# A change to a kernel

A Trainium2 kernel in raw Bass. Each change is traced through the code before it is run; then its result is given, and at the end why.

## The inputs

From the reference program:

~~~python
kernel_name = 'mk_xattn_ffn_d1_seqx_r8_0d9b15'
~~~

The reference program's inputs, by name, type and shape:

~~~text
x: float32 [32, 128, 128]
ctx_1024: float32 [32, 128, 128]
L0_xattn_Wq: float32 [128, 128]
L0_xattn_bq: float32 [128]
L0_xattn_Wk: float32 [128, 128]
L0_xattn_bk: float32 [128]
L0_xattn_Wv: float32 [128, 128]
L0_xattn_bv: float32 [128]
L0_xattn_Wo: float32 [128, 128]
L0_xattn_bo: float32 [128]
L0_ffn_Wr: float32 [128, 8]
L0_ffn_br: float32 [8]
L0_ffn_W1: float32 [8, 128, 512]
L0_ffn_b1: float32 [8, 512]
L0_ffn_W2: float32 [8, 512, 256]
L0_ffn_b2: float32 [8, 256]
L0_ffn_W3: float32 [8, 256, 128]
L0_ffn_b3: float32 [8, 128]
~~~

## The kernel

This version passes the check below. Parts that the changes do not touch are left out, as marked.

~~~python
import concourse.bass as bass
from concourse import mybir
from contextlib import ExitStack
F32 = mybir.dt.float32
F32R = mybir.dt.float32r
BF16 = mybir.dt.bfloat16
I32 = mybir.dt.int32
ALU = mybir.AluOpType
ACT = mybir.ActivationFunctionType
AX = mybir.AxisListType
P = 128
D = 128
NB = 32
NH = 16
DH = 8
NG = 4
NJ = 4
PAIRS = NB // 2
T = 2 * P
NE = 8
D1, D2 = 4 * D, 2 * D
EPS = 1e-5
SCALE = DH ** -0.5
TOKENS = NB * P
REGION = TOKENS + P
ROW = 2 * D + 1
NT = NB + NE - 1
WB = NE * REGION
NU = 3
NG6 = 2 * NU
WA = D1 + 2 * D + 6
C_ID, C_LT, C_ONE, C_MASK, C_FIRST, C_REGION, C_TRI, C_JT = 0, P, 2 * P, 3 * P, 3 * P + 4, 3 * P + 12, 3 * P + 20, 3 * P + 84
C_HALF = C_JT + NT
C_TOK = C_HALF + 2
C_ALL = C_TOK + NB
def build(nc, x, ctxT, wqT, wkT, wvT, woT, bqk, bv, bo, wr, br, wa, w2, b3, cst, tok, out):
    scratch = nc.dram_tensor("scratch", (WB + P, ROW), F32, kind="Internal").ap()
    ctx = ExitStack()
    with ctx:
        def sb(name, shape, dt=F32, where=ctx):
            return where.enter_context(nc.sbuf_tensor(name, shape, dt))
        def sem(name):
            return ctx.enter_context(nc.semaphore(name))
        C = sb("C", [P, C_ALL])
        Tok = sb("Tok", [P, NB], I32)
        LtOne = sb("LtOne", [P, 2, P], BF16)
        WqkT = sb("WqkT", [P, 2, D])
# ... lines 48 to 57 left out
        X = sb("X", [P, NB, D])
# ... lines 59 to 79 left out
        padrow = sb("padrow", [P, NE], I32)
        PadTile = sb("PadTile", [P, ROW])
        with ExitStack() as att:
            ctxs = sb("ctxs", [P, 2, T], where=att)
            xnT = sb("xnT", [P, T], where=att)
            HL = sb("HL", [P, 4, T], where=att)
            HLm = sb("HLm", [P, 3, NJ, T], where=att)
            Qst = sb("Qst", [P, 2, NG, T], where=att)
            Kbd = sb("Kbd", [P, 2, NG, NJ, T], where=att)
            Kst = sb("Kst", [P, 2, NG, T], where=att)
            Qbd = sb("Qbd", [P, 2, NG, NJ, T], where=att)
            Vst = sb("Vst", [P, 2, 2, 8, DH, 4], where=att)
            shiftT = sb("shiftT", [2 * NH, P], where=att)
            Ex = sb("Ex", [P, NG, NJ * P], where=att)
            OTs = sb("OTs", [P, 4 * P], where=att)
            On = sb("On", [P, D], where=att)
            OT = sb("OT", [P, P], where=att)
            x2T = sb("x2T", [P, T], where=att)
        with ExitStack() as ffn:
            cnt = sb("cnt", [P, NE], where=ffn)
# ... lines 100 to 109 left out
            G = sb("G", [P, 2 * NU, ROW], where=ffn)
            GT = sb("GT", [P, NU, P], where=ffn)
# ... lines 112 to 115 left out
            XB = sb("XB", [P, NU, D], where=ffn)
            OUT = sb("OUT", [P, NU, D], where=ffn)
        ps = [ctx.enter_context(nc.psum_tensor(f"bank{k}", [P, 512], F32)) for k in range(8)]
        psT, psS, psO, psD, psA, psM = ps[0:2], ps[2:4], ps[4], ps[5], ps[6], ps[7]
        ps1, ps2, psY, psX = ps[0:4], ps[4:6], ps[6], ps[7]
        S = {}
        for name in """x_in ctx_in0 ctx_in1 wqk_in wv_in wo_in small_in w_in tok_in
                const_zero lt_ready bd_zero
                ln_stats ln_rstd xn_ready xnT_ps xnT_sb v_ps v_sb qk_ps hi_ready lo_ready masked masked_act
                s_in kst_in qbd_in s_ps max_done shT_ps shT_sb shift_in
                st_ps exp_done pv_ps ot_sb d_ps on_ready e_ps oT_sb f_ps bias_added x2_ready x2n_ready
                ln2_stats ln2_rstd numbered x2T_ps x2T_sb lg_ps onehot_ready rk_ps pos_ready scattered
                c_ln c_shift c_norm c_ln2 c_lg0 c_lg c_pos c_tab base_ready
                tables pad_in passed
                g_ps g_sb w_ready l1_ps h1_ready l2_ps h2_ready l3_ps xb_ready y_ready""".split():
            S[name] = sem(name)
        for g in range(NG6):
            S[f"g_in{g}"] = sem(f"g_in{g}")
            S[f"stored{g}"] = sem(f"stored{g}")
        def apart(eng):
            eng.sem_inc(S["passed"], 1)
        TOTAL = {"x_in": 32}
        for names, total in (("xn_ready xnT_ps xnT_sb v_ps v_sb qk_ps lo_ready masked ln_stats ln_rstd", PAIRS),
                             ("ln2_stats ln2_rstd numbered x2n_ready x2T_ps x2T_sb lg_ps onehot_ready rk_ps pos_ready", PAIRS),
                             ("hi_ready", 2 * PAIRS), ("masked_act", 3 * PAIRS), ("bias_added c_lg0", PAIRS), ("s_in", 32 * PAIRS),
                             ("kst_in qbd_in", 48 * PAIRS), ("shift_in scattered", 16 * NB), ("s_ps st_ps exp_done max_done", 4 * NB),
                             ("c_shift pv_ps", 2 * NB), ("c_pos", 4 * PAIRS),
                             ("shT_ps shT_sb ot_sb d_ps on_ready e_ps oT_sb f_ps x2_ready", NB)):
            for name in names.split():
                TOTAL[name] = total
        def W(eng, name, value):
            if isinstance(value, int):
                value = min(value, TOTAL.get(name, value))
                if value <= 0:
                    return
            eng.wait_ge(S[name], value)
            if not isinstance(value, int) and eng in (nc.sync, nc.gpsimd):
                apart(eng)
        class Chain:
            def __init__(self, eng, name, turn, per):
                self.eng, self.name, self.base, self.per, self.k = eng, name, turn * per, per, 0
            def did(self, ins):
                self.k += 1
                assert self.k <= self.per, self.name
                ins.then_inc(S[self.name], 1)
            def again(self, alone=False):
                value = self.base + self.k
                self.eng.wait_ge(S[self.name], value)
                if alone and not isinstance(value, int):
                    apart(self.eng)
        FIRST, LAST = -3, PAIRS + 1
        def turns_of(eng, first, stop, by):
            return eng.Fori(first, stop - by + 1, by)
        def all_steps(eng, step):
            for i in range(FIRST, 3):
                step(i, i % 2)
            with turns_of(eng, 3, PAIRS - 3, 2) as i:
                step(i, 1)
                step(i + 1, 0)
            for i in range(PAIRS - 3, LAST + 1):
                step(i, i % 2)
        def on(i, shift, lo=0, hi=PAIRS):
            return not isinstance(i, int) or lo <= i + shift < hi
        def moved(eng, name, m, c):
            eng.wait_ge(S[f"{name}{c % NG6}"], 16 * (m + c // NG6 + 1))
            if not isinstance(m, int) and eng in (nc.sync, nc.gpsimd):
                apart(eng)
        def column(table, m, c):
            return table[0:1, c:c + 1] if isinstance(m, int) else table[0:1, bass.ds(NG6 * m + c, 1)]
        def all_tiles(eng, step, head, tail):
            for c in range(head):
                step(0, c)
            with eng.Fori(0, (NT - head - tail) // NG6) as m:
                for c in range(head, head + NG6):
                    step(m, c)
            for c in range(NT - tail, NT):
                step(0, c)
        block = ctx.enter_context(nc.Block())
        @block.sync
        def _(sp):
            sp.dma_start(X[:, 0:4, :], x[:, 0:4, :]).then_inc(S["x_in"], 16)
            sp.dma_start(C[:], cst).then_inc(S["small_in"], 16)
            sp.dma_start(WqkT[:, 0, :], wqT).then_inc(S["wqk_in"], 16)
            sp.dma_start(WqkT[:, 1, :], wkT).then_inc(S["wqk_in"], 16)
# ... lines 200 to 206 left out
            sp.dma_start(Tok[:], tok).then_inc(S["tok_in"], 16)
            sp.dma_start(X[:, 4:NB, :], x[:, 4:NB, :]).then_inc(S["x_in"], 16)
            def step(i, par):
                for k in range(2):
                    n = 2 * i + k
                    if not isinstance(i, int) or 0 <= n + 1 < NB:
                        b, kk = (par + k) % 2, 1 - k
                        W(sp, "shT_sb", n + 2)
                        W(sp, "st_ps", 4 * (n - 2))
                        sp.dma_start(Qbd[96:98, b, :, :, kk * P:(kk + 1) * P].rearrange("r g j t -> r (g j) t"),
                                     shiftT[:, :]).then_inc(S["shift_in"], 16)
                    if k == 0 and on(i, 3):
                        W(sp, "qk_ps", i + 2)
                        W(sp, "v_ps", i + 2)
                        sp.dma_start(ctxs[:, (par + 1) % 2, :], ctxT[:, (i + 3) * T:(i + 4) * T] if isinstance(i, int)
                                     else ctxT[:, bass.ds((i + 3) * T, T)]).then_inc(S[f"ctx_in{(par + 1) % 2}"], 16)
                    if k == 1 and on(i, 2):
                        W(sp, "masked", i + 3)
                        W(sp, "masked_act", 3 * (i + 3))
                        W(sp, "s_ps", 8 * (i + 1))
                        if isinstance(i, int) and i == -2:
                            sp.wait_ge(S["bd_zero"], 5)
                        sp.dma_start(Qst[0:32, par, :, :], HL[:, 0, :]).then_inc(S["s_in"], 16)
                        sp.dma_start(Kbd[0:32, par, :, :, :].rearrange("r g j t -> r g (j t)"),
                                     HLm[:, 2, :, :].rearrange("p j t -> p (j t)")).then_inc(S["s_in"], 16)
                        W(sp, "st_ps", 8 * (i + 1))
                        for s, part in enumerate((2, 3, 2)):
                            sp.dma_start(Kst[32 * s:32 * s + 32, par, :, :], HL[:, part, :]).then_inc(S["kst_in"], 16)
                        for s, part in enumerate((0, 0, 1)):
                            sp.dma_start(Qbd[32 * s:32 * s + 32, par, :, :, :].rearrange("r g j t -> r g (j t)"),
                                         HLm[:, part, :, :].rearrange("p j t -> p (j t)")).then_inc(S["qbd_in"], 16)
                if not isinstance(i, int):
                    return
                if i == -2:
                    sp.dma_start(WAll[:], wa).then_inc(S["w_in"], 16)
                    sp.dma_start(B3[:], b3).then_inc(S["w_in"], 16)
                if i == -1:
                    sp.dma_start(W2All[:], w2).then_inc(S["w_in"], 16)
# ... lines 245 to 248 left out
            for e in range(NE):
                r = sp.value_load(padrow[0:1, e:e + 1], min_val=0, max_val=WB - P)
                sp.dma_start(scratch[bass.ds(r, P), :], PadTile[:]).then_inc(S["pad_in"], 16)
            sp.wait_ge(S["scattered"], 16 * NB)
            sp.wait_ge(S["pad_in"], 16 * (NE + 1))
            sp.wait_ge(S["tables"], 3)
            def tile(m, c):
                if c >= NG6:
                    moved(sp, "stored", m, c - NG6)
                r = sp.value_load(column(trow_i, m, c), min_val=0, max_val=WB)
                sp.dma_start(G[:, c % NG6, :], scratch[bass.ds(r, P), :]).then_inc(S[f"g_in{c % NG6}"], 16)
# ... lines 260 to 263 left out
        def _(pe):
            mm = nc.tensor.matmul
            def a_transpose(i):
                W(pe, "xn_ready", i + 4)
                W(pe, "v_sb", i + 2)
                W(pe, "c_pos", 4 * (i - 1))
                for k in range(2):
                    ins = nc.tensor.transpose(psA[:, k * P:(k + 1) * P], xn[:, k, :], ident)
                ins.then_inc(S["xnT_ps"], 1)
            def ctx_here(p, par):
                W(pe, f"ctx_in{par}", 8 * p + 16 - 8 * par)
            def a_qk(i, par):
                ctx_here(i + 2, par)
                W(pe, "xnT_sb", i + 3)
                W(pe, "x2T_sb", i - 1)
                mm(psA[:, 0:T], WqkT[:, 0, :], xnT[:], start=True, stop=True)
                mm(psA[:, T:2 * T], WqkT[:, 1, :], ctxs[:, par, :], start=True, stop=True).then_inc(S["qk_ps"], 1)
            def a_values(i, par):
                ctx_here(i + 1, (par + 1) % 2)
                W(pe, "lo_ready", i + 3)
                W(pe, "x2T_sb", i - 1)
                W(pe, "xnT_sb", i + 3)
                for k in range(2):
                    ins = mm(psA[:, k * P:(k + 1) * P], ctxs[:, (par + 1) % 2, k * P:(k + 1) * P], WvT[:],
                             start=True, stop=True)
                return ins
            def scores(n, b, k, j):
                if j == 0 and k == 0:
                    W(pe, "s_in", 32 * (n // 2 + 1) if isinstance(n, int) else 16 * n + 32)
                W(pe, "max_done", 4 * n + j - 1)
                mm(psS[j % 2][:, :], Qst[:, b, j, k * P:(k + 1) * P].bitcast(F32R),
                   Kbd[:, b, j, :, k * P:(k + 1) * P].bitcast(F32R), start=True, stop=True).then_inc(S["s_ps"], 1)
            def scores_t(n, b, k, g):
                if g == 0:
                    if k == 0:
                        W(pe, "kst_in", 48 * (n // 2 + 1) if isinstance(n, int) else 24 * n + 48)
                        W(pe, "qbd_in", 48 * (n // 2 + 1) if isinstance(n, int) else 24 * n + 48)
                    W(pe, "shift_in", 16 * (n + 1))
                W(pe, "exp_done", 4 * n + g - 1)
                mm(psT[g % 2][:, :], Kst[:, b, g, k * P:(k + 1) * P].bitcast(F32R),
                   Qbd[:, b, g, :, k * P:(k + 1) * P].bitcast(F32R), start=True, stop=True).then_inc(S["st_ps"], 1)
            def weighted(n, b, k, rd):
                W(pe, "exp_done", 4 * n + 2 * rd + 2)
                if rd == 0:
                    W(pe, "ot_sb", n)
                for c in range(4):
                    u = 4 * rd + c
                    ins = mm(psO[32 * c:32 * c + 32, rd * T:(rd + 1) * T],
                             Vst[:, b, k, u, :, :].rearrange("p d j -> p (d j)"),
                             Ex[:, u // 2, (u % 2) * T:(u % 2 + 1) * T], start=True, stop=True,
                             tile_position=(0, 32 * c))
                ins.then_inc(S["pv_ps"], 1)
            def out_t(n):
                W(pe, "ot_sb", n + 1)
                W(pe, "oT_sb", n)
                for rd in range(2):
                    for j in range(2):
                        ins = nc.tensor.transpose(psD[:, j * T + rd * P:j * T + (rd + 1) * P],
                                                  OTs[:, rd * T + j * P:rd * T + (j + 1) * P], ident)
                ins.then_inc(S["d_ps"], 1)
            def step(i, par):
                for k in range(2):
                    n = 2 * i + k
                    b1 = (par + 1) % 2
                    exists = lambda s: not isinstance(i, int) or 0 <= n + s < NB
                    if exists(0):
                        scores_t(n, par, k, 0)
                        scores_t(n, par, k, 1)
                    if exists(-2):
                        W(pe, "oT_sb", n - 1)
                        W(pe, "shT_sb", n + 1)
                        mm(psM[:, 256:384], OT[:], WoT[:], start=True, stop=True).then_inc(S["f_ps"], 1)
                    if exists(2):
                        scores(n + 2, b1, k, 0)
                        scores(n + 2, b1, k, 1)
                    if k == 0 and on(i, -2):
                        W(pe, "x2T_sb", i - 1)
                        W(pe, "x2_ready", n - 1)
                        for kk in range(2):
                            ins = mm(psM[:, 384 + kk * NE:384 + (kk + 1) * NE], x2T[:, kk * P:(kk + 1) * P], Wr[:],
                                     start=True, stop=True)
                        ins.then_inc(S["lg_ps"], 1)
                    if k == 0 and on(i, 2):
                        a_qk(i, par)
                    if exists(1):
                        W(pe, "c_shift", 2 * (n + 2))
                        W(pe, "x2_ready", n - 1)
                        if k == 0:
                            W(pe, "c_lg0", i - 1)
                        nc.tensor.transpose(psM[0:2 * NH, 0:P], shift[:], ident).then_inc(S["shT_ps"], 1)
                    if exists(-1):
                        out_t(n - 1)
                    if exists(0):
                        weighted(n, par, k, 0)
                        scores_t(n, par, k, 2)
                        scores_t(n, par, k, 3)
                    if exists(2):
                        scores(n + 2, b1, k, 2)
                        scores(n + 2, b1, k, 3)
                    if k == 0 and on(i, 1):
                        a_values(i, par).then_inc(S["v_ps"], 1)
                    if k == 0 and on(i, -2):
                        W(pe, "onehot_ready", i - 1)
                        if not on(i, 1):
                            W(pe, "x2T_sb", i - 1)
                        lt, one = LtOne[:, 0, :], LtOne[:, 1, :]
                        mm(psA[:, 256:264], lt, onehot[:, 0, :], start=True, stop=True)
                        mm(psA[:, 264:272], lt, onehot[:, 1, :], start=True, stop=False)
                        mm(psA[:, 264:272], one, onehot[:, 0, :], start=False, stop=True)
                        mm(psA[:, 272:280], one, onehot[:, 0, :], start=True, stop=False)
                        mm(psA[:, 272:280], one, onehot[:, 1, :], start=False, stop=True).then_inc(S["rk_ps"], 1)
                    if k == 1 and on(i, 3):
                        a_transpose(i)
# ... lines 377 to 381 left out
                    if k == 1 and on(i, -1):
# ... lines 383 to 386 left out
                        for kk in range(2):
                            ins = nc.tensor.transpose(psA[:, kk * P:(kk + 1) * P], Row[:, b1, kk, D:2 * D], ident)
                        ins.then_inc(S["x2T_ps"], 1)
            pe.wait_ge(S["small_in"], 16)
            pe.wait_ge(S["wqk_in"], 48)
            pe.wait_ge(S["wv_in"], 32)
            pe.wait_ge(S["wo_in"], 64)
            pe.wait_ge(S["lt_ready"], 1)
            pe.wait_ge(S["bd_zero"], 5)
            all_steps(pe, step)
            pe.wait_ge(S["c_pos"], 4 * PAIRS)
            def load(m, c):
                moved(pe, "g_in", m, c)
                W(pe, "g_sb", NG6 * m + c)
                nc.tensor.transpose(psX[:, 0:P], G[:, c % NG6, D:2 * D], ident).then_inc(S["g_ps"], 1)
            def layer1(m, c):
                t, u, b = NG6 * m + c, c % NU, c % 2
                pe.wait_ge(S["g_sb"], t + 1)
                pe.wait_ge(S["w_ready"], t + 1)
                if c >= 2:
                    pe.wait_ge(S["h1_ready"], 4 * (t - 1))
                for f in range(4):
                    ins = mm(ps1[2 * b + f // 2][:, (f % 2) * P:(f % 2 + 1) * P], Ws[:, u, f * P:(f + 1) * P],
                             GT[:, u, :], start=True, stop=True)
                    if f % 2:
                        ins.then_inc(S["l1_ps"], 1)
            def layer2(m, c):
                t, u = NG6 * m + c, c % NU
                for h in range(2):
                    if c >= 1:
                        pe.wait_ge(S["h2_ready"], 2 * (t - 1) + h + 1)
                    for f in range(4):
                        if h == 0:
                            pe.wait_ge(S["h1_ready"], 4 * t + f + 1)
                        ins = mm(ps2[h][:, 0:P], W2s[:, u, f * D2 + h * P:f * D2 + (h + 1) * P],
                                 H1[:, u, f, :], start=(f == 0), stop=(f == 3))
                    ins.then_inc(S["l2_ps"], 1)
            def layer3(m, c):
                t, u = NG6 * m + c, c % NU
                W(pe, "y_ready", t)
                for h in range(2):
                    pe.wait_ge(S["h2_ready"], 2 * t + h + 1)
                    ins = mm(psY[:, 0:D], H2[:, u, h, :], Ws[:, u, D1 + h * D:D1 + (h + 1) * D],
                             start=(h == 0), stop=(h == 1))
                ins.then_inc(S["l3_ps"], 1)
            def turn(m, c):
                layer1(m, c)
                if c >= 2:
                    layer3(m, c - 2)
                if c + 1 < NT:
                    load(m, c + 1)
                if c >= 1:
                    layer2(m, c - 1)
# ... lines 440 to 445 left out
        def _(act):
            A = nc.scalar.activation
            def exponentials(n, g):
                W(act, "st_ps", 4 * n + g + 1)
                W(act, "pv_ps", 2 * (n - 1) + g // 2 + 1)
                A(Ex[:, g, :], psT[g % 2][:, :], ACT.Exp, scale=SCALE).then_inc(S["exp_done"], 1)
            def masks(i, first, stop):
                W(act, "lo_ready", i + 3)
                W(act, "qbd_in", 48 * (i + 2))
                for j in range(first, stop):
                    nc.scalar.mul(HLm[:, :, j, :], HL[:, 0:3, :],
                                  C[:, C_MASK + j:C_MASK + j + 1]).then_inc(S["masked_act"], 1)
            def step(i, par):
                for k in range(2):
                    n = 2 * i + k
                    b1 = (par + 1) % 2
                    exists = lambda s: not isinstance(i, int) or 0 <= n + s < NB
                    if exists(-1):
                        W(act, "pv_ps", 2 * n)
                        W(act, "d_ps", n - 1)
                        nc.scalar.copy(OTs[:], psO[:, :]).then_inc(S["ot_sb"], 1)
                    if exists(0):
                        exponentials(n, 0)
                        exponentials(n, 1)
                    if k == 0 and on(i, 2):
                        W(act, "qk_ps", i + 3)
                        W(act, "kst_in", 48 * (i + 2))
                        W(act, "s_in", 32 * (i + 2))
                        W(act, "masked", i + 2)
                        for q in range(2):
                            A(HL[:, 2 * q, :].bitcast(F32R), psA[:, q * T:(q + 1) * T], ACT.Identity,
                              bias=Bqk[:, q:q + 1]).then_inc(S["hi_ready"], 1)
                    if exists(1):
                        W(act, "shT_ps", n + 2)
                        W(act, "shift_in", 16 * (n + 1))
                        nc.scalar.copy(shiftT[:], psM[0:2 * NH, 0:P]).then_inc(S["shT_sb"], 1)
                    if k == 1 and on(i, 2):
                        masks(i, 3, 4)
                    if exists(0):
                        exponentials(n, 2)
                        exponentials(n, 3)
                    if k == 1 and on(i, 3):
                        W(act, "xnT_ps", i + 4)
                        W(act, "qk_ps", i + 3)
                        nc.scalar.copy(xnT[:], psA[:, 0:T]).then_inc(S["xnT_sb"], 1)
                    if k == 0 and on(i, 2):
                        masks(i, 1, 2)
                    if exists(-1):
                        W(act, "e_ps", n)
                        W(act, "f_ps", n - 1)
                        nc.scalar.copy(OT[:], psD[:, 0:P]).then_inc(S["oT_sb"], 1)
                    if k == 0 and on(i, 2):
                        masks(i, 2, 3)
                    if k == 1 and on(i, -1):
                        W(act, "x2T_ps", i)
                        W(act, "lg_ps", i - 1)
                        nc.scalar.copy(x2T[:], psA[:, 0:T]).then_inc(S["x2T_sb"], 1)
            act.wait_ge(S["small_in"], 16)
            act.wait_ge(S["wqk_in"], 48)
            all_steps(act, step)
            def transposed(m, c):
                t, u = NG6 * m + c, c % NU
                act.wait_ge(S["g_ps"], t + 1)
                if c >= NU:
                    act.wait_ge(S["l1_ps"], 2 * (t - NU + 1))
                nc.scalar.copy(GT[:, u, :], psX[:, 0:P]).then_inc(S["g_sb"], 1)
            def hidden1(m, c):
                t, u, b = NG6 * m + c, c % NU, c % 2
                for f in range(4):
                    if f % 2 == 0:
                        act.wait_ge(S["l1_ps"], 2 * t + f // 2 + 1)
                    if f == 0 and c >= NU:
                        act.wait_ge(S["l2_ps"], 2 * (t - NU + 1))
                    A(H1[:, u, f, :], ps1[2 * b + f // 2][:, (f % 2) * P:(f % 2 + 1) * P], ACT.Gelu,
                      bias=Ws[:, u, D1 + 2 * D + f:D1 + 2 * D + f + 1]).then_inc(S["h1_ready"], 1)
            def hidden2(m, c):
                t, u = NG6 * m + c, c % NU
                for h in range(2):
                    act.wait_ge(S["l2_ps"], 2 * t + h + 1)
                    if h == 0 and c >= NU:
                        act.wait_ge(S["l3_ps"], t - NU + 1)
                    A(H2[:, u, h, :], ps2[h][:, 0:P], ACT.Gelu,
                      bias=Ws[:, u, D1 + 2 * D + 4 + h:D1 + 2 * D + 5 + h]).then_inc(S["h2_ready"], 1)
            def turn(m, c):
                hidden1(m, c)
                if c + 1 < NT:
                    transposed(m, c + 1)
                if c >= 1:
                    hidden2(m, c - 1)
            act.wait_ge(S["tables"], 3)
            transposed(0, 0)
            all_tiles(act, turn, NU, NG6)
            hidden2(0, NT - 1)
        @block.vector
        def _(dve):
            V = nc.vector
            V.memset(Vst[:], 1.0).then_inc(S["bd_zero"], 1)
            V.memset(Kst[96:P, :, :, :], 1.0).then_inc(S["bd_zero"], 1)
            V.memset(Qbd[96:P, :, :, :, :], 0.0).then_inc(S["bd_zero"], 1)
            dve.wait_ge(S["small_in"], 16)
            V.tensor_copy(LtOne[:].rearrange("p a b -> p (a b)"), C[:, C_LT:C_LT + 2 * P]).then_inc(S["lt_ready"], 1)
            V.tensor_copy(base[:], C[:, C_REGION:C_REGION + NE]).then_inc(S["base_ready"], 1)
            dve.wait_ge(S["wqk_in"], 48)
            dve.wait_ge(S["wv_in"], 32)
            dve.wait_ge(S["wo_in"], 64)
            dve.wait_ge(S["bd_zero"], 5)
            def maxima(n, j):
                W(dve, "s_ps", 4 * n + j + 1)
                W(dve, "c_shift", 2 * n)
                V.tensor_reduce(negmax[:, 4 * j:4 * j + 4], psS[j % 2][:, :].rearrange("p (a b) -> p a b", b=P),
                                axis=AX.X, op=ALU.max, negate=True).then_inc(S["max_done"], 1)
            def token(m):
                return X[:, m, :] if isinstance(m, int) else X[:, bass.ds(m, 1), :].rearrange("p a b -> p (a b)")
            def slot(i, par, k):
                n = 2 * i + k
                b1 = (par + 1) % 2
                exists = lambda s: not isinstance(i, int) or 0 <= n + s < NB
                residual, nextmax, outputs = exists(-2), exists(2), exists(-1)
# ... lines 564 to 575 left out
                if residual:
                    W(dve, "f_ps", n - 1)
                    W(dve, "bias_added", i)
                    W(dve, "scattered", 32 * (i - 2))
                    V.tensor_tensor(x2, psM[:, 256:384], token(n - 2), op=ALU.add).then_inc(S["x2_ready"], 1)
                if values:
                    W(dve, "v_ps", i + 2)
                    W(dve, "rk_ps", i - 1)
                    W(dve, "pv_ps", 4 * i)
                    V.tensor_tensor(Vst[:, b1, :, :, :, 0:2].rearrange("p b u d j -> p b (u d) j"),
                                    psA[:, 0:T].rearrange("p (b c j) -> p b c j", b=2, j=2),
                                    Bv[:].rearrange("p (c j) -> p c j", j=2).unsqueeze(1).to_broadcast([P, 2, 64, 2]),
                                    op=ALU.add).then_inc(S["v_sb"], 1)
                if k == 1 and norm:
                    W(dve, "ln_rstd", p + 1)
# ... lines 591 to 597 left out
                if router:
                    W(dve, "lg_ps", q + 1)
                    V.tensor_tensor(logit[:], psM[:, 384:400].rearrange("p (k e) -> p k e", e=NE), both(Br[:]),
                                    op=ALU.add).then_inc(S["c_lg0"], 1)
                if residual:
                    dve.wait_ge(S["x2_ready"], n - 1)
# ... lines 604 to 633 left out
                if residual and k == 1:
                    ln2.again()
                    V.tensor_scalar(mv2[:, :, 1], mv2[:, :, 1], EPS, None, op0=ALU.add).then_inc(S["ln2_stats"], 1)
                if outputs:
                    nrm.again()
# ... lines 639 to 680 left out
                if k == 0 and norm:
                    ln.again()
                    V.tensor_scalar(mv[:, :, 1], mv[:, :, 1], EPS, None, op0=ALU.add).then_inc(S["ln_stats"], 1)
                if router:
                    W(dve, "rk_ps", q + 1)
# ... lines 686 to 695 left out
            def step(i, par):
                for k in range(2):
                    slot(i, par, k)
            all_steps(dve, step)
            tab = Chain(dve, "c_tab", 0, 13)
            def link(ins):
                tab.did(ins)
                tab.again()
# ... lines 704 to 718 left out
            link(V.scalar_tensor_tensor(tdone[:], texp[:], float(REGION), tdone[:], op0=ALU.mult, op1=ALU.add))
            V.tensor_scalar(wexp_i[:], texp[:], float(NE - 1), None, op0=ALU.min).then_inc(S["tables"], 1)
            V.tensor_scalar(trow_i[:], tdone[:], float(WB), None, op0=ALU.min).then_inc(S["tables"], 1)
            dve.wait_ge(S["tables"], 3)
            dve.wait_ge(S["w_in"], 48)
            def copy_weights(m, c):
                e = dve.value_load(column(wexp_i, m, c), min_val=0, max_val=NE - 1)
                if c >= NU:
                    dve.wait_ge(S["l3_ps"], NG6 * m + c - NU + 1)
                V.tensor_copy(Ws[:, c % NU, :], WAll[:, bass.ds(e, 1), :].rearrange("p a b -> p (a b)"))
                V.tensor_copy(W2s[:, c % NU, :], W2All[:, bass.ds(e, 1), :].rearrange("p a b -> p (a b)")
                              ).then_inc(S["w_ready"], 1)
            def result(m, c):
                t, u = NG6 * m + c, c % NU
                dve.wait_ge(S["l3_ps"], t + 1)
                dve.wait_ge(S["xb_ready"], t + 1)
                if c >= NU:
                    moved(dve, "stored", m, c - NU)
                V.tensor_tensor(OUT[:, u, :], psY[:, 0:D], XB[:, u, :], op=ALU.add).then_inc(S["y_ready"], 1)
            def turn(m, c):
                if c >= NU:
                    result(m, c - NU)
                copy_weights(m, c)
            all_tiles(dve, turn, NG6, NU)
            for c in range(NT - NU, NT):
                result(0, c)
        @block.gpsimd
        def _(pool):
            G_ = nc.gpsimd
            G_.memset(Qst[:], 0.0).then_inc(S["bd_zero"], 1)
            G_.memset(Kbd[:], 0.0).then_inc(S["bd_zero"], 1)
            G_.memset(PadTile[:], 0.0).then_inc(S["const_zero"], 1)
            pool.wait_ge(S["const_zero"], 1)
            G_.memset(PadTile[:, 2 * D:ROW].bitcast(I32), TOKENS).then_inc(S["const_zero"], 1)
            pool.wait_ge(S["small_in"], 16)
            pool.wait_ge(S["wo_in"], 64)
            pool.wait_ge(S["tok_in"], 16)
            pool.wait_ge(S["x_in"], 32)
            half = C[:, C_HALF:C_HALF + 2]
            def step(i, par):
                b1 = (par + 1) % 2
                if on(i, 2):
                    p = i + 2
                    W(pool, "xn_ready", p + 1)
                    for kk in range(2):
                        m = 2 * p + kk
                        src = X[:, m, :] if isinstance(m, int) else X[:, bass.ds(m, 1), :].rearrange("p a b -> p (a b)")
                        ins = G_.tensor_tensor(src, src, Bo[:], op=ALU.add)
                    ins.then_inc(S["bias_added"], 1)
                    W(pool, "lo_ready", i + 3)
                    W(pool, "qbd_in", 48 * (i + 2))
                    W(pool, "s_in", 32 * (i + 2))
                    G_.tensor_scalar(HLm[:, :, 0, :], HL[:, 0:3, :], C[:, C_MASK:C_MASK + 1], 0.0,
                                     op0=ALU.mult, op1=ALU.add).then_inc(S["masked"], 1)
                if on(i, 3):
                    W(pool, "ln_stats", i + 4)
                    W(pool, "xn_ready", i + 3)
                    G_.tensor_tensor(rstd[:], mv[:, :, 1], half, op=ALU.pow).then_inc(S["ln_rstd"], 1)
                if on(i, -2):
                    W(pool, "pos_ready", i - 1)
                    W(pool, "x2n_ready", i - 1)
                    W(pool, "numbered", i - 1)
                    W(pool, "x2T_ps", i - 1)
                    for kk in range(2):
                        G_.indirect_dma_start(
                            out=scratch, out_offset=bass.IndirectOffsetOnAxis(ap=pos[:, par, kk:kk + 1], axis=0),
                            in_=Row[:, par, kk, :], in_offset=None).then_inc(S["scattered"], 16)
                if on(i, -1):
                    q = i - 1
                    W(pool, "scattered", 32 * (i - 2))
                    for kk in range(2):
                        m = 2 * q + kk
                        srct = Tok[:, m:m + 1] if isinstance(m, int) else Tok[:, bass.ds(m, 1)]
                        ins = G_.tensor_copy(Row[:, b1, kk, 2 * D:ROW].bitcast(I32), srct)
                    ins.then_inc(S["numbered"], 1)
                    W(pool, "ln2_stats", i)
                    W(pool, "x2n_ready", q)
                    G_.tensor_tensor(rstd2[:], mv2[:, :, 1], half, op=ALU.pow).then_inc(S["ln2_rstd"], 1)
            all_steps(pool, step)
            W(pool, "tables", 3)
            pool.wait_ge(S["w_in"], 48)
            def residual(m, c):
                e = pool.value_load(column(wexp_i, m, c), min_val=0, max_val=NE - 1)
                moved(pool, "g_in", m, c)
                if c >= NU:
                    W(pool, "y_ready", NG6 * m + c - NU + 1)
                G_.tensor_tensor(XB[:, c % NU, :], G[:, c % NG6, 0:D],
                                 B3[:, bass.ds(e, 1), :].rearrange("p a b -> p (a b)"),
                                 op=ALU.add).then_inc(S["xb_ready"], 1)
            def store(m, c):
                W(pool, "y_ready", NG6 * m + c + 1)
                G_.indirect_dma_start(
                    out=out,
                    out_offset=bass.IndirectOffsetOnAxis(ap=G[:, c % NG6, 2 * D:ROW].bitcast(I32), axis=0),
                    in_=OUT[:, c % NU, :], in_offset=None, bounds_check=TOKENS - 1, oob_is_err=False
                ).then_inc(S[f"stored{c % NG6}"], 16)
            def turn(m, c):
                if c >= NU:
                    store(m, c - NU)
                residual(m, c)
# ... lines 819 to 823 left out
def kernel(**inputs):
# ... lines 825 to 838 left out
    w3 = a["L0_ffn_W3"].reshape(NE, 2, P, D).transpose(2, 0, 1, 3).reshape(P, NE, 2 * D)
    b1 = a["L0_ffn_b1"].reshape(NE, 4, P).transpose(2, 0, 1)
    b2 = a["L0_ffn_b2"].reshape(NE, 2, P).transpose(2, 0, 1)
    w2 = a["L0_ffn_W2"].reshape(NE, 4, P, D2).transpose(2, 0, 1, 3).reshape(P, NE, 4 * D2)
    p = np.arange(P)
    cst = np.zeros((P, C_ALL), f)
    cst[:, C_ID:C_ID + P] = np.eye(P)
    cst[:, C_LT:C_LT + P] = p[:, None] < p[None, :]
    cst[:, C_ONE:C_ONE + P] = 1
    cst[:, C_MASK:C_MASK + NJ] = ((p[:, None] >> 2) & 3) == np.arange(NJ)
    cst[:, C_FIRST:C_FIRST + NE] = NE - np.arange(NE)
    cst[:, C_REGION:C_REGION + NE] = REGION * np.arange(NE)
    cst[:, C_TRI:C_TRI + 64] = (np.arange(NE)[None, :] <= np.arange(NE)[:, None]).reshape(1, 64)
    cst[:, C_JT:C_JT + NT] = np.arange(NT)
    cst[:, C_HALF:C_HALF + 2] = -0.5
    arrays = {
        "x": a["x"].transpose(1, 0, 2),
# ... lines 856 to 873 left out
    aps = {k: nc.dram_tensor(f"in_{k}", v.shape, mybir.dt.from_np(v.dtype), kind="ExternalInput").ap()
           for k, v in arrays.items()}
    out = nc.dram_tensor("out", (TOKENS, D), F32, kind="ExternalOutput").ap()
# ... lines 877 to 880 left out
~~~

## The check

Each version is built for the chip and then run in the instruction-level simulator with its race detector on. The run must end, and the outputs must be finite and agree with the reference within bounds. A version can fail by a data race, a semaphore race, a deadlock, NaN or inf, wrong values, a read of memory that it has not written, or a refusal by the build. The simulator fills memory that was never written with NaN and refuses most reads of bytes that still belong to an earlier tile.

## Change 1, to the kernel above

~~~diff
--- before.py
+++ after.py
@@ -32,7 +32,8 @@
 C_ID, C_LT, C_ONE, C_MASK, C_FIRST, C_REGION, C_TRI, C_JT = 0, P, 2 * P, 3 * P, 3 * P + 4, 3 * P + 12, 3 * P + 20, 3 * P + 84
 C_HALF = C_JT + NT
 C_TOK = C_HALF + 2
-C_ALL = C_TOK + NB
+C_GROUP = C_TOK + NB
+C_ALL = C_GROUP + NG
 def build(nc, x, ctxT, wqT, wkT, wvT, woT, bqk, bv, bo, wr, br, wa, w2, b3, cst, tok, out):
     scratch = nc.dram_tensor("scratch", (WB + P, ROW), F32, kind="Internal").ap()
     ctx = ExitStack()
@@ -83,9 +84,8 @@
             ctxs = sb("ctxs", [P, 2, T], where=att)
             xnT = sb("xnT", [P, T], where=att)
             HL = sb("HL", [P, 4, T], where=att)
-            HLm = sb("HLm", [P, 3, NJ, T], where=att)
-            Qst = sb("Qst", [P, 2, NG, T], where=att)
-            Kbd = sb("Kbd", [P, 2, NG, NJ, T], where=att)
+            HLm = sb("HLm", [P, 2, 3, NJ, T], where=att)
+            Hg = sb("Hg", [P, 2, NG, T], where=att)
             Kst = sb("Kst", [P, 2, NG, T], where=att)
             Qbd = sb("Qbd", [P, 2, NG, NJ, T], where=att)
             Vst = sb("Vst", [P, 2, 2, 8, DH, 4], where=att)
@@ -122,7 +122,7 @@
         for name in """x_in ctx_in0 ctx_in1 wqk_in wv_in wo_in small_in w_in tok_in
                 const_zero lt_ready bd_zero
                 ln_stats ln_rstd xn_ready xnT_ps xnT_sb v_ps v_sb qk_ps hi_ready lo_ready masked masked_act
-                s_in kst_in qbd_in s_ps max_done shT_ps shT_sb shift_in
+                kst_in qbd_in s_ps max_done shT_ps shT_sb shift_in
                 st_ps exp_done pv_ps ot_sb d_ps on_ready e_ps oT_sb f_ps bias_added x2_ready x2n_ready
                 ln2_stats ln2_rstd numbered x2T_ps x2T_sb lg_ps onehot_ready rk_ps pos_ready scattered
                 c_ln c_shift c_norm c_ln2 c_lg0 c_lg c_pos c_tab base_ready
@@ -137,7 +137,7 @@
         TOTAL = {"x_in": 32}
         for names, total in (("xn_ready xnT_ps xnT_sb v_ps v_sb qk_ps lo_ready masked ln_stats ln_rstd", PAIRS),
                              ("ln2_stats ln2_rstd numbered x2n_ready x2T_ps x2T_sb lg_ps onehot_ready rk_ps pos_ready", PAIRS),
-                             ("hi_ready", 2 * PAIRS), ("masked_act", 3 * PAIRS), ("bias_added c_lg0", PAIRS), ("s_in", 32 * PAIRS),
+                             ("hi_ready", 2 * PAIRS), ("masked_act", 3 * PAIRS), ("bias_added c_lg0", PAIRS),
                              ("kst_in qbd_in", 48 * PAIRS), ("shift_in scattered", 16 * NB), ("s_ps st_ps exp_done max_done", 4 * NB),
                              ("c_shift pv_ps", 2 * NB), ("c_pos", 4 * PAIRS),
                              ("shT_ps shT_sb ot_sb d_ps on_ready e_ps oT_sb f_ps x2_ready", NB)):
@@ -223,18 +223,14 @@
                     if k == 1 and on(i, 2):
                         W(sp, "masked", i + 3)
                         W(sp, "masked_act", 3 * (i + 3))
-                        W(sp, "s_ps", 8 * (i + 1))
                         if isinstance(i, int) and i == -2:
-                            sp.wait_ge(S["bd_zero"], 5)
-                        sp.dma_start(Qst[0:32, par, :, :], HL[:, 0, :]).then_inc(S["s_in"], 16)
-                        sp.dma_start(Kbd[0:32, par, :, :, :].rearrange("r g j t -> r g (j t)"),
-                                     HLm[:, 2, :, :].rearrange("p j t -> p (j t)")).then_inc(S["s_in"], 16)
+                            sp.wait_ge(S["bd_zero"], 3)
                         W(sp, "st_ps", 8 * (i + 1))
                         for s, part in enumerate((2, 3, 2)):
                             sp.dma_start(Kst[32 * s:32 * s + 32, par, :, :], HL[:, part, :]).then_inc(S["kst_in"], 16)
                         for s, part in enumerate((0, 0, 1)):
                             sp.dma_start(Qbd[32 * s:32 * s + 32, par, :, :, :].rearrange("r g j t -> r g (j t)"),
-                                         HLm[:, part, :, :].rearrange("p j t -> p (j t)")).then_inc(S["qbd_in"], 16)
+                                         HLm[:, par, part, :, :].rearrange("p j t -> p (j t)")).then_inc(S["qbd_in"], 16)
                 if not isinstance(i, int):
                     return
                 if i == -2:
@@ -287,12 +283,14 @@
                     ins = mm(psA[:, k * P:(k + 1) * P], ctxs[:, (par + 1) % 2, k * P:(k + 1) * P], WvT[:],
                              start=True, stop=True)
                 return ins
-            def scores(n, b, k, j):
+            def scores(p, b, k, j):
+                n = 2 * p + k
                 if j == 0 and k == 0:
-                    W(pe, "s_in", 32 * (n // 2 + 1) if isinstance(n, int) else 16 * n + 32)
+                    W(pe, "masked", p + 1)
+                    W(pe, "masked_act", 3 * (p + 1))
                 W(pe, "max_done", 4 * n + j - 1)
-                mm(psS[j % 2][:, :], Qst[:, b, j, k * P:(k + 1) * P].bitcast(F32R),
-                   Kbd[:, b, j, :, k * P:(k + 1) * P].bitcast(F32R), start=True, stop=True).then_inc(S["s_ps"], 1)
+                mm(psS[j % 2][:, :], Hg[:, b, j, k * P:(k + 1) * P].bitcast(F32R),
+                   HLm[:, b, 2, :, k * P:(k + 1) * P].bitcast(F32R), start=True, stop=True).then_inc(S["s_ps"], 1)
             def scores_t(n, b, k, g):
                 if g == 0:
                     if k == 0:
@@ -334,8 +332,8 @@
                         W(pe, "shT_sb", n + 1)
                         mm(psM[:, 256:384], OT[:], WoT[:], start=True, stop=True).then_inc(S["f_ps"], 1)
                     if exists(2):
-                        scores(n + 2, b1, k, 0)
-                        scores(n + 2, b1, k, 1)
+                        scores(i + 1, b1, k, 0)
+                        scores(i + 1, b1, k, 1)
                     if k == 0 and on(i, -2):
                         W(pe, "x2T_sb", i - 1)
                         W(pe, "x2_ready", n - 1)
@@ -358,8 +356,8 @@
                         scores_t(n, par, k, 2)
                         scores_t(n, par, k, 3)
                     if exists(2):
-                        scores(n + 2, b1, k, 2)
-                        scores(n + 2, b1, k, 3)
+                        scores(i + 1, b1, k, 2)
+                        scores(i + 1, b1, k, 3)
                     if k == 0 and on(i, 1):
                         a_values(i, par).then_inc(S["v_ps"], 1)
                     if k == 0 and on(i, -2):
@@ -392,7 +390,7 @@
             pe.wait_ge(S["wv_in"], 32)
             pe.wait_ge(S["wo_in"], 64)
             pe.wait_ge(S["lt_ready"], 1)
-            pe.wait_ge(S["bd_zero"], 5)
+            pe.wait_ge(S["bd_zero"], 3)
             all_steps(pe, step)
             pe.wait_ge(S["c_pos"], 4 * PAIRS)
             def load(m, c):
@@ -449,11 +447,12 @@
                 W(act, "st_ps", 4 * n + g + 1)
                 W(act, "pv_ps", 2 * (n - 1) + g // 2 + 1)
                 A(Ex[:, g, :], psT[g % 2][:, :], ACT.Exp, scale=SCALE).then_inc(S["exp_done"], 1)
-            def masks(i, first, stop):
+            def masks(i, par, first, stop):
                 W(act, "lo_ready", i + 3)
-                W(act, "qbd_in", 48 * (i + 2))
+                W(act, "qbd_in", 48 * (i + 1))
+                W(act, "s_ps", 8 * (i + 1))
                 for j in range(first, stop):
-                    nc.scalar.mul(HLm[:, :, j, :], HL[:, 0:3, :],
+                    nc.scalar.mul(HLm[:, par, :, j, :].bitcast(F32R), HL[:, 0:3, :],
                                   C[:, C_MASK + j:C_MASK + j + 1]).then_inc(S["masked_act"], 1)
             def step(i, par):
                 for k in range(2):
@@ -470,7 +469,6 @@
                     if k == 0 and on(i, 2):
                         W(act, "qk_ps", i + 3)
                         W(act, "kst_in", 48 * (i + 2))
-                        W(act, "s_in", 32 * (i + 2))
                         W(act, "masked", i + 2)
                         for q in range(2):
                             A(HL[:, 2 * q, :].bitcast(F32R), psA[:, q * T:(q + 1) * T], ACT.Identity,
@@ -480,7 +478,7 @@
                         W(act, "shift_in", 16 * (n + 1))
                         nc.scalar.copy(shiftT[:], psM[0:2 * NH, 0:P]).then_inc(S["shT_sb"], 1)
                     if k == 1 and on(i, 2):
-                        masks(i, 3, 4)
+                        masks(i, par, 3, 4)
                     if exists(0):
                         exponentials(n, 2)
                         exponentials(n, 3)
@@ -489,13 +487,13 @@
                         W(act, "qk_ps", i + 3)
                         nc.scalar.copy(xnT[:], psA[:, 0:T]).then_inc(S["xnT_sb"], 1)
                     if k == 0 and on(i, 2):
-                        masks(i, 1, 2)
+                        masks(i, par, 1, 2)
                     if exists(-1):
                         W(act, "e_ps", n)
                         W(act, "f_ps", n - 1)
                         nc.scalar.copy(OT[:], psD[:, 0:P]).then_inc(S["oT_sb"], 1)
                     if k == 0 and on(i, 2):
-                        masks(i, 2, 3)
+                        masks(i, par, 2, 3)
                     if k == 1 and on(i, -1):
                         W(act, "x2T_ps", i)
                         W(act, "lg_ps", i - 1)
@@ -548,7 +546,6 @@
             dve.wait_ge(S["wqk_in"], 48)
             dve.wait_ge(S["wv_in"], 32)
             dve.wait_ge(S["wo_in"], 64)
-            dve.wait_ge(S["bd_zero"], 5)
             def maxima(n, j):
                 W(dve, "s_ps", 4 * n + j + 1)
                 W(dve, "c_shift", 2 * n)
@@ -745,8 +742,6 @@
         @block.gpsimd
         def _(pool):
             G_ = nc.gpsimd
-            G_.memset(Qst[:], 0.0).then_inc(S["bd_zero"], 1)
-            G_.memset(Kbd[:], 0.0).then_inc(S["bd_zero"], 1)
             G_.memset(PadTile[:], 0.0).then_inc(S["const_zero"], 1)
             pool.wait_ge(S["const_zero"], 1)
             G_.memset(PadTile[:, 2 * D:ROW].bitcast(I32), TOKENS).then_inc(S["const_zero"], 1)
@@ -765,10 +760,14 @@
                         src = X[:, m, :] if isinstance(m, int) else X[:, bass.ds(m, 1), :].rearrange("p a b -> p (a b)")
                         ins = G_.tensor_tensor(src, src, Bo[:], op=ALU.add)
                     ins.then_inc(S["bias_added"], 1)
+                    W(pool, "hi_ready", 2 * (i + 3))
+                    W(pool, "s_ps", 8 * (i + 1))
+                    for g in range(NG):
+                        G_.tensor_scalar(Hg[:, par, g, :].bitcast(F32R), HL[:, 0, :],
+                                         C[:, C_GROUP + g:C_GROUP + g + 1], 0.0, op0=ALU.mult, op1=ALU.add)
                     W(pool, "lo_ready", i + 3)
-                    W(pool, "qbd_in", 48 * (i + 2))
-                    W(pool, "s_in", 32 * (i + 2))
-                    G_.tensor_scalar(HLm[:, :, 0, :], HL[:, 0:3, :], C[:, C_MASK:C_MASK + 1], 0.0,
+                    W(pool, "qbd_in", 48 * (i + 1))
+                    G_.tensor_scalar(HLm[:, par, :, 0, :].bitcast(F32R), HL[:, 0:3, :], C[:, C_MASK:C_MASK + 1], 0.0,
                                      op0=ALU.mult, op1=ALU.add).then_inc(S["masked"], 1)
                 if on(i, 3):
                     W(pool, "ln_stats", i + 4)
@@ -846,6 +845,7 @@
     cst[:, C_LT:C_LT + P] = p[:, None] < p[None, :]
     cst[:, C_ONE:C_ONE + P] = 1
     cst[:, C_MASK:C_MASK + NJ] = ((p[:, None] >> 2) & 3) == np.arange(NJ)
+    cst[:, C_GROUP:C_GROUP + NG] = (p[:, None] & 3) == np.arange(NG)
     cst[:, C_FIRST:C_FIRST + NE] = NE - np.arange(NE)
     cst[:, C_REGION:C_REGION + NE] = REGION * np.arange(NE)
     cst[:, C_TRI:C_TRI + 64] = (np.arange(NE)[None, :] <= np.arange(NE)[:, None]).reshape(1, 64)
~~~

### Trace

1. Hunks in order.
   - Constants: C grows by NG columns at C_GROUP.
   - Buffers: HLm becomes [P, 2, 3, NJ, T]. Qst and Kbd go and Hg [P, 2, NG, T] arrives.
   - s_in leaves the semaphore names and TOTAL.
   - SP: the Qst/Kbd DMAs and the s_ps wait go, bd_zero becomes 3, and Qbd is filled from HLm[:, par].
   - PE: `scores(p, b, k, j)` reads Hg and HLm[:, b, 2] behind masked and masked_act. Calls pass i + 1, and bd_zero becomes 3.
   - ACT: masks take par, wait qbd_in 48*(i+1) and s_ps 8*(i+1), and write as F32R. The s_in wait goes.
   - DVE: the bd_zero wait goes.
   - Pool: two memsets go, four Hg products are added behind hi_ready and s_ps, and the HLm wait becomes qbd_in 48*(i+1).
   - Host: cst gets the group mask.

2. Is the score product the same? The old DMA put partition 4r+g of HL[:, 0] in Qst[r, g], and 4r+g of HLm part 2 in Kbd[r, g, j]. The new product sums all 128 partitions, with Hg zero unless p & 3 == g. The surviving terms are p = 4r+g, with mask j on the K side. Each output is [128, 4*128] = 512 fp32, one bank. The unused Qst and Kbd rows were zeros, so the value is the same.

3. Space and operands. HLm adds 12288 bytes per partition, Hg equals Qst at 8192, and Kbd gives back 32768, so the total falls. Hg and HLm are in SBUF, legal for Pool, ACT and PE. Both writers of HLm and the writer of Hg use bitcast(F32R). C_GROUP follows C_TOK + NB, and cst is allocated with C_ALL, so columns and host agree.

4. Who guards HL? ACT writes HL[:, 0] and HL[:, 2] for pair i+2 after `W(act, "kst_in", 48 * (i + 2))` and `W(act, "masked", i + 2)`. Pair i+1's Hg products come before its masked increment on Pool. By the Trainium skill's GPSIMD page each core takes its own share in order, so completion of the last instruction on all eight cores covers the earlier Hg shares. The Qst DMA was the only reader under s_in. This closes.

5. Hg and HLm against PE. For pair 2 (i = 0, par 0), Pool and ACT wait s_ps 8. Pair 0's two blocks give 4 increments each, so 8 means pair 0's scores are over. PE for pair 2 waits masked 3 and masked_act 9, which cover Pool's j = 0 and ACT's j = 1, 2, 3. For pair 15 (i = 13) the wait is s_ps 112, pairs 0 to 13. Closed by `W(act, "s_ps", 8 * (i + 1))` and its Pool twin.

6. bd_zero. Three DVE memsets remain, for Vst, Kst and Qbd rows 96 up, so 3 is reachable. DVE lost its own wait, while v_sb writes over the Vst memset. That write waits v_ps, and PE issues a_values only after `pe.wait_ge(S["bd_zero"], 3)`, so the order holds through PE. SP waits 3 at i = -2. The shiftT DMA into Qbd[96:98] needs shT_sb, hence PE after the same wait.

7. Could the new waits deadlock? At i = 0, ACT and Pool need pair 0's scores, which PE issues at step -1 needing masked 1 and masked_act 3, from step -2. Pair 1's scores at PE step 0 need ACT and Pool step -1. The loop is not closed. Pool's hi_ready 2*(i+3) is two increments per pair, right for pair i+2.

8. qbd_in. The HLm wait moved from 48*(i+2) to 48*(i+1). With two HLm buffers, pair i+2 overwrites pair i's half, and pair i's three Qbd DMAs bring the nominal count to 48*(i+1). The number fits the buffer. Is it met only by those DMAs? That depends on whether pair i+1's Qbd DMAs can be in flight before pair i's have landed.

9. Early trips by hand. SP at step -2, k = 1 issues pair 0's three qbd DMAs (total 48). At step -1, k = 1 it issues pair 1's (total 96). Before those it waits masked 2, masked_act 6 and st_ps 8*0, the last skipped. In the old code masked 2 and masked_act 4..6 each stood behind qbd_in 48*(-1+2) = 48, so pair 0 had landed before pair 1 was issued. Now Pool and ACT at i = -1 wait 48*0, which W skips. Other waits on that path:
   - kst_in 48 at ACT covers the Kst DMAs only, issued earlier than the Qbd ones.
   - shT_sb and the shift_in wait at ACT concern another DMA.
   - qk_ps and v_ps concern PE work that reads no Qbd.
   - st_ps 4*(n-2) at n = -1 is skipped.
   None names qbd_in for pair 0.

10. Consequence at PE. scores_t for block 0 waits qbd_in 48, with up to 96 in issued increments. The Trainium skill's DMA page warns that two DMAs in flight on one semaphore let the later one's engine completions fill the count, and that queue order does not order completion. So 48 can be met partly by pair 1, while a Qbd part of pair 0 is still landing. ACT's and Pool's wait at i = 0 before overwriting HLm[:, 0] names the same count, 48.

11. Middle trip, i = 6. SP at step 5 issues pair 7's Qbd DMAs after masked 8, masked_act 24, st_ps 48. st_ps 48 covers pairs 0 to 5, whose scores_t needed qbd_in 288. The masks of pair 7 also waited 288. Pair 6's DMAs end at 336 and nothing on this path waits 336. PE step 6, and masks(6), then wait 336 while 384 may be issued. The same overlap recurs on every pair up to the last two.

12. Could hidden DVE lines restore the order? The lo writes are partly left out (slot). They write HL[:, 1] and HL[:, 3], whose DMA reader is the Kst one. No printed DVE line names qbd_in. The verdict rests on the printed waits. For contrast, ctx_in0/1, g_in and stored are split per slot, and the Pool wait `scattered` 32*(i-2) is preceded by DVE's same wait before the residual write. kst_in remains complete, since ACT waits 48*(i+2) before the next HL.

13. Weighing. Arithmetic, space, s_ps counts, bd_zero and HL guards hold. The fault is the shared qbd_in, now with two pairs in flight and waits on the lower count. It is met first at PE's qbd_in 48 for pair 0, and is a wait that different increments can meet. The underlying data race on Qbd is the second possibility. A semaphore race is forecast.

Verdict before the run: it fails with a semaphore race (chance of passing: 10 in 100).

### Result

The version failed with a semaphore race.

~~~text
SemaphoreRace: SP (I-88) increments semaphore 125:qbd_in from 48 to 64 and is not ordered after PE (I-733)'s wait for it >= 48, which can be met by SP (I-73) (incremented it to 16), SP (I-74) (incremented it to 32), SP (I-75) (incremented it to 48) and also by SP (I-74) (incremented it to 32), SP (I-75) (incremented it to 48) and this update: on hardware the wait may pass after either.
~~~

## Trying a fix

Step 10 found it, with step 9's missing order: PE I-733 is the wait `qbd_in` 48; I-73 to I-75 are pair 0's DMAs, and I-88 (48 to 64) is pair 1's first. SP must await earlier Qbd completions before issuing more; `kst_in` already has that order through ACT.

~~~diff
--- before.py
+++ after.py
@@ -229,4 +229,5 @@
                         for s, part in enumerate((2, 3, 2)):
                             sp.dma_start(Kst[32 * s:32 * s + 32, par, :, :], HL[:, part, :]).then_inc(S["kst_in"], 16)
+                        W(sp, "qbd_in", 48 * (i + 2))
                         for s, part in enumerate((0, 0, 1)):
                             sp.dma_start(Qbd[32 * s:32 * s + 32, par, :, :, :].rearrange("r g j t -> r g (j t)"),
~~~

Before pair i+2's Qbd DMAs, SP now waits for all 48*(i+2) earlier increments. Waits by PE, ACT and Pool on a lower count therefore cannot be met by the newer pair. At i = -2 the value is 0 and skipped; at i = 13 it is 720 of 768. The awaited DMAs were already issued, so no cycle arises, and both HLm halves remain. A second hidden fault in the changed score path is the main risk. Chance of passing: 88 in 100.

The patched version passed the check.

The run confirms that the added SP wait closes the reported race and the check reports no second fault; the patched version was not run on a chip. It cures the fault: a pair's Qbd increments now come after all earlier ones have arrived. Both HLm halves stay, but two pairs' Qbd DMAs can no longer be in flight together, and SP's later DMAs queue behind the wait. That "SP must await" is too strict, since this wait is one mend and not the only one: a `qbd_in` semaphore for each half, as `ctx_in0` and `ctx_in1` are split, would also keep the next pair's increments out of a pair's count.

## Why change 1 failed

Where no other order shows that the counted DMAs have landed, a wait for at least a count on a DMA semaphore is safe only if each increment that it did not count is ordered after the wait, or after the increments that it counted. Before the change, the masks' `W(act, "qbd_in", 48 * (i + 2))` and its Pool twin gave the second order: SP needs `masked` and `masked_act` before it issues a pair, so the pair before had landed.

A chip would be exposed too: the Trainium skill's DMA page reports stale partitions from this pattern, so PE could read unfinished Qbd rows (not run).

The trace in hindsight. The forecast of a semaphore race was right, by the real cause. Step 9 decided it, with the skipped 48*0 wait; step 10 named PE's wait, and step 11's 288, 336 and 384 recount correctly.

One side remark in step 12 is false: "They write HL[:, 1] and HL[:, 3], whose DMA reader is the Kst one". The Kst DMAs take parts 2, 3, 2, so of these two only HL[:, 3] has that reader; HL[:, 1] is read by the mask products. That step also rested on left-out lines of `slot`, and the result settles its doubt: they do not restore the order.

In the patched version the masks' unchanged wait for 48*(i+1) excludes an overwrite of HLm before a DMA has read it, since newer increments can no longer fill that count.

To carry over. When a wait on a DMA semaphore is relaxed or dropped, for example because a buffer is doubled, check whether that wait also kept two trips' DMAs from sharing one semaphore in flight. If it did, and no other order remains, a count for the older trip can be met by the newer one's increments.
